# A change to a kernel

A Trainium2 kernel in Tile for eight cores. Each change is traced through the code before it is run; then its result is given, and at the end why.

## The inputs

From the reference program:

~~~python
kernel_name = 'mk_early_fusion_d1_tok_img768_r4_eb64e7'
~~~

The reference program's inputs, by name, type and shape, before any split over the cores:

~~~text
x: bfloat16 [32, 3, 64, 64]
txt: bfloat16 [32, 128, 192]
L0_tok_ln_gamma: bfloat16 [3840]
L0_tok_ln_beta: bfloat16 [3840]
L0_tok_W: bfloat16 [3840, 192]
L0_tok_b: bfloat16 [192]
L0_attn_W_Q: bfloat16 [12, 192, 64]
L0_attn_W_K: bfloat16 [12, 192, 64]
L0_attn_W_V: bfloat16 [12, 192, 64]
L0_attn_W_O: bfloat16 [768, 192]
L0_ffn_Wr: bfloat16 [192, 8]
L0_ffn_w1: bfloat16 [8, 192, 768]
L0_ffn_b1: bfloat16 [8, 768]
L0_ffn_w2: bfloat16 [8, 768, 192]
L0_ffn_b2: bfloat16 [8, 192]
~~~

## The kernel

This version passes the check below. Parts that the changes do not touch are left out, as marked.

~~~python
import numpy as np
import concourse.bass as bass
import concourse.tile as tile
from concourse import mybir
from concourse.libnrt import get_dma_mask_from_physical, logical_to_physical_core_id
F32 = mybir.dt.float32
BF = mybir.dt.bfloat16
FH = mybir.dt.float16
U32 = mybir.dt.uint32
ALU = mybir.AluOpType
ACTF = mybir.ActivationFunctionType
AX = mybir.AxisListType
C = 160
CAPACITY = 864
ZMIN, ZMAX, NKMAX = 1e-26, 1e26, float(C)
NH = 12
PAIRS = 6
def input_shard_spec():
    return {}
def _consts():
    p = np.arange(128)
    b, i = p // 32, p % 32
    ident = np.eye(128)
# ... lines 24 to 27 left out
    bgt = [np.tile((b[None, :] > k), (128, 1)) for k in range(3)]
# ... lines 29 to 35 left out
    iota1 = np.tile(np.arange(1, C + 1), (128, 1))
    iota640 = np.tile(np.arange(640), (128, 1))
# ... lines 38 to 47 left out
    chA = np.concatenate([ident, causal, wm.reshape(128, 324)], 1).astype(np.float16)
# ... lines 49 to 88 left out
def kernel(tc, ins, outs):
    nc = tc.nc
    out = outs[0]
    V, S, G, T = nc.vector, nc.scalar, nc.gpsimd, nc.tensor
    ET = mybir.EngineType
# ... lines 94 to 100 left out
    buf = nc.dram_tensor("gather_buf", [32, 144, 192], BF)
    from contextlib import ExitStack
    with ExitStack() as es:
# ... lines 104 to 106 left out
        pB = es.enter_context(tc.psum_pool(name="pB", bufs=3))
# ... lines 108 to 110 left out
        warm = sb.tile([128, 512], BF, name="warm")
        V.memset(warm[:], 0.0)
        dmy = sb.tile([128, 1], F32, name="dmy")
        V.memset(dmy[:], 0.0)
        D = early.tile([16, 3 * 18 * 64 + 2], BF, name="D")
        V.memset(D[:, 1:3457].rearrange("p (c r w) -> p c r w", c=3, w=64)[:, :, 0:18:17, :], 0.0)
        V.memset(D[:, 0:3458:3457], 0.0)
        Wq = [sb.tile([128, 2, 12, 64], BF, name="w" + nm) for nm in ("Q", "K", "V")]
        for w in Wq:
            V.memset(w[96:128].rearrange("p u h k -> p (u h k)").bitcast(F32), 0.0)
        chA = sb.tile([128, 580], FH, name="chA")
        chB = sb.tile([128, chB_np.shape[1]], FH, name="chB")
        cs = sb.tile([128, 64], F32, name="cs")
        cl = early.tile([128, 256], F32, name="cl")
        gb = early.tile([128, 2, 30], BF, name="gb")
        tokb = early.tile([128, 192], BF, name="tokb")
        wr = sb.tile([96, 2, 8], BF, name="wr")
        b2b = sb.tile([128, 8, 192], BF, name="b2b")
        b2r = sb.tile([128, 2, 192], BF, name="b2r")
        w1 = sb.tile([128, 2, 8, 768], BF, name="w1")
        w2 = sb.tile([128, 8, 3, 2, 192], BF, name="w2")
        wo = sb.tile([128, 3, 2, 192], BF, name="wo")
        bm = sb.tile([128, 128], FH, name="bm")
        with tc.manual_schedule(engines={ET.SP, ET.Activation, ET.Pool}):
            pid = nc.sync.partition_id()
            pidg = nc.gpsimd.partition_id()
            txt_sb = sb.tile([128, 4, 192], BF, name="txt_sb")
            nc.sync.dma_start(out=txt_sb[:], in_=ins["txt"].rearrange("(j r) s d -> r s j d", r=8)[bass.ds(pid, 1)].rearrange("r s j d -> (r s) j d"))
            tW = early.tile([128, 2, 15, 192], BF, name="tW")
            def load_w(eng, i, nm, u):
                eng.dma_start(out=Wq[i][0:96, u], in_=ins["L0_attn_W_" + nm].rearrange("h m k -> m h k")[96 * u:96 * u + 96])
# ... lines 142 to 159 left out
            Tt = early.tile([64, 3, 18, 18], BF, name="Tt")
# ... lines 161 to 186 left out
        def cbv(k):
            return chB[:, offs_c[k][0]:offs_c[k][1]]
        ident, causal, wmask = chA[:, 0:128], chA[:, 128:256], chA[0:64, 256:580]
        imgmask, strict, onesb = cbv("imgmask"), cbv("strict"), cbv("ones")
        bgt = [cbv("bgt%d" % k) for k in range(3)]
        selK = cbv("selK").rearrange("p (e k) -> p e k", k=2)
        selR, iota1, iota640 = cbv("selR"), cbv("iota1"), cbv("iota640")
# ... lines 194 to 197 left out
        h = sb.tile([128, 5, 192], F32, name="h")
        X1 = sb.tile([128, 5, 2, 128], FH, name="X1")
        X2 = sb.tile([128, 5, 256], FH, name="X2")
# ... lines 201 to 204 left out
        def halves(ap):
            return ap.rearrange("p (u k) -> p u k", u=2)
        def layernorm(src, dst, tag):
            n = len(src)
            st = wk.tile([128, n, 6], F32, tag="lnst" + tag)
            mv = wk.tile([128, n, 2], F32, tag="lnmv" + tag)
            rs = wk.tile([128, n], F32, tag="lnrs" + tag)
            for i in range(n):
                V.bn_stats(st[:, i, :], src[i])
            for i in range(n):
                V.bn_aggr(mv[:, i, :], st[:, i, :])
            S.activation(rs[:], mv[:, :, 1], ACTF.Ln, bias=epsc)
            S.activation(rs[:], rs[:], ACTF.Exp, scale=-0.5)
            for i in range(n):
                V.tensor_scalar(dst[i], halves(src[i]), mv[:, i, 0:1], rs[:, i:i + 1], ALU.subtract, ALU.mult)
        cnt_ev = [0]
        def evac(o, i, eng=None):
            if eng is None:
                cnt_ev[0] += 1
                eng = "v" if cnt_ev[0] % 2 else "s"
            if eng == "v":
                V.tensor_copy(o, i)
            else:
                S.activation(o, i, ACTF.Copy)
        xT = sb.tile([128, 2, 5, 128], FH, name="xT")
        def xpose(src, dst, k, eng):
            m = dst.shape[0]
            ps = pB.tile([m, 2, 128], FH, tag="b")
            for u in range(2):
                T.transpose(ps[:, u], src[:, k, u, 0:m], ident)
            evac(dst[:, :, k, :], ps[:], eng)
        mcm = tc.manual_schedule(engines={ET.PE, ET.Activation, ET.DVE, ET.Pool})
        mcm.__enter__()
        V.memset(X2[:, :, 224:225], 1.0)
        tG = early.tile([128, 2, 15, 128], BF, name="tG")
        G.memset(tG[:].rearrange("p h c (b i) -> p (h c) b i", b=4)[:, :, :, 16:32], 0.0)
        qT = sb.tile([128, 6, 5, 128], FH, name="qT")
        kT = sb.tile([128, 6, 5, 128], FH, name="kT")
        Vt = sb.tile([128, 5, 12, 65], FH, name="Vt")
        V.memset(Vt[:, :, :, 64:65], 1.0)
        PT = sb.tile([128, 6, 2, 4, 128], BF, name="PT")
        PX = sb.tile([128, 6, 2, 128], BF, name="PX")
        PI = sb.tile([128, 6, 2, 128], BF, name="PI")
        wps0 = pA.tile([128, 2, 512], F32, tag="a")
        for i in range(17):
            T.matmul(wps0[:, 0, :], warm[:, 0:128], warm[:], start=True, stop=True)
        imp = pC.tile([128, 512], F32, tag="c")
        ftgt = [imp[:, 384:512]]
        def fill(n, first=False):
            w = ftgt[0].shape[-1]
            for _ in range(max(n, n * 384 // w)):
                T.matmul(ftgt[0], warm[:, 0:128], warm[:, 0:w], start=first and _ == 0, stop=True, skip_group_check=True)
        layernorm([txt_sb[:, k, :] for k in range(4)], [X1[:, k, :, 0:96] for k in range(4)], "t")
        for k in range(4):
            xpose(X1, xT, k, "s")
        identb = early.tile([64, 64], BF, name="identb")
        V.tensor_copy(identb[:], ident[0:64, 0:64])
        V.tensor_copy(X2[:, :, 225:226], cs[:, 24:29].unsqueeze(2))
        def proj(i, t, eng=None):
            dst = (qT, kT)[i]
            ps = pB.tile([128, 4, 128], F32, tag="b")
            for u in range(2):
                T.matmul(ps[:], Wq[i][:, u, 2 * t:2 * t + 2, :], xT[:, u, 0:4, :], start=(u == 0), stop=(u == 1))
            evac(dst[:, t, 0:4, :], ps[:], eng or "vs"[i])
        sps = {}
        def smm(t):
            ps = pA.tile([128, 2, 4, 128], F32, tag="a")
            sps[t] = ps
            for b in range(4):
                for p in range(2):
                    pr = slice(64 * p, 64 * p + 64)
                    T.matmul(ps[:, p, b, :], kT[pr, t, b, :], qT[pr, t, b, :], start=True, stop=True)
        def sexp(t, eng):
            S.activation(PT[:, t], sps[t][:], ACTF.Exp, scale=0.125)
            eng.tensor_tensor(PT[:, t], PT[:, t], causal.unsqueeze(1).unsqueeze(1).to_broadcast([128, 2, 4, 128]), ALU.mult)
        def vproj(t, engs):
            for hf in range(2):
                ps = pB.tile([128, 6, 64], F32, tag="b")
                for u in range(2):
                    T.matmul(ps[:], xT[:, u, t, :], Wq[2][:, u, 6 * hf:6 * hf + 6, :], start=(u == 0), stop=(u == 1))
                evac(Vt[:, t, 6 * hf:6 * hf + 6, 0:64], ps[:], engs[hf])
        imp0 = imp[:, 384:512]
        edges = [Tt[:, c, 1:17, 1:17] for c in range(3)] + [Tt[:, :, 1:17, 0:18:17], Tt[:, :, 1:17, 1:17:15], Tt[:, :, 0:18:17, 1:17], Tt[:, :, 1:17:15, 1:17]]
        st = early.tile([64, 7, 6], F32, name="ist")
        stv = st[:].rearrange("p a (h k) -> p (a h) k", k=3)
        sm = early.tile([64, 8], F32, name="sm")
        scr = early.tile([64, 4, 14], F32, name="scr")
        offs = [(1, 1), (1, 0), (1, 2), (0, 1), (2, 1)]
        Tw = early.tile([64, 5, 3, 16, 16], BF, name="Tw")
# ... lines 294 to 296 left out
        irs = early.tile([128, 4], F32, name="irs")
        def istats():
            V.tensor_tensor(Tt[:], Tt[:], wmask.unsqueeze(1).to_broadcast([64, 3, 324]).rearrange("p c (r w) -> p c r w", r=18), ALU.mult)
            for i in range(7):
                V.bn_stats(st[:, i], edges[i])
            V.scalar_tensor_tensor(scr[:, 0], stv[:, :, 1], 1.0, wc14, ALU.mult, ALU.mult, accum_out=sm[:, 0:1])
            V.tensor_scalar(sm[:, 1:2], sm[:, 0:1], -1.0, None, ALU.mult)
        def ivar():
            V.tensor_scalar(scr[:, 1], stv[:, :, 1], sm[:, 0:1], None, ALU.subtract)
            V.scalar_tensor_tensor(scr[:, 2], stv[:, :, 2], 1.0, wv14, ALU.mult, ALU.mult, accum_out=sm[:, 2:3])
            V.tensor_tensor(scr[:, 3], scr[:, 1], wc14, ALU.mult)
            V.scalar_tensor_tensor(scr[:, 0], scr[:, 3], 1.0, scr[:, 1], ALU.mult, ALU.mult, accum_out=sm[:, 3:4])
            V.tensor_tensor(sm[:, 4:5], sm[:, 2:3], sm[:, 3:4], ALU.add)
        def irstd():
            T.matmul(Eps, Esel, sm[:, 4:5], start=False, stop=True, skip_group_check=True)
            S.activation(irs[:, 1:2], Eps, ACTF.Ln, bias=epsc)
            S.activation(irs[:, 1:2], irs[:, 1:2], ACTF.Exp, scale=-0.5)
        def window(s, eng):
            r0, c0 = offs[s]
            src = Tt[:, :, r0:r0 + 16, c0:c0 + 16]
            if eng == "s":
                S.activation(Tw[:, s], src, ACTF.Identity, bias=sm[:, 1:2])
            else:
                V.tensor_scalar(Tw[:, s], src, sm[:, 0:1], None, ALU.subtract)
        def wtrans(s):
            for hf in range(2):
                for c in range(3):
                    T.transpose(tps[:, hf, s * 3 + c, :], Tw[:, s, c, 8 * hf:8 * hf + 8, :].rearrange("p a b -> p (a b)"), identb[:])
        def gscale(hf):
            V.tensor_tensor(tG[:, hf].rearrange("p c (b i) -> p c b i", b=4)[:, :, :, 0:16], tps[:, hf, 0:15, :].rearrange("p c (b i) -> p c b i", b=4),
                            gv[:, hf].unsqueeze(2).unsqueeze(3).to_broadcast([128, 15, 4, 16]), ALU.mult)
        def amat(hf):
            for c5 in range(15):
                T.matmul(Aps, tG[:, hf, c5, :], tW[:, hf, c5, :], start=False, stop=(hf == 1 and c5 == 14), skip_group_check=True)
        def bmat():
            for n in range(30):
                hf, c5, q = n // 15, n % 15, n % 4
                T.matmul(Bps[32 * q:32 * q + 32, :], bv_[:, hf, c5:c5 + 1].to_broadcast([128, 32]), tW[:, hf, c5, :], start=(n < 4), stop=(n >= 26), skip_group_check=True, tile_position=(0, 32 * q))
        B4 = early.tile([128, 192], F32, name="B4")
        fill(1, True)
# ... lines 337 to 351 left out
        tps = pA.tile([128, 2, 16, 64], BF, tag="a")
# ... lines 353 to 357 left out
        Bt = pB.tile([128, 2, 192], F32, tag="b")
# ... lines 359 to 362 left out
        proj(1, 3, "s")
        T.matmul(imp2, selQ, B4[:], start=True, stop=True, skip_group_check=True)
        ivar()
        Bsb = early.tile([128, 192], F32, name="Bsb")
# ... lines 367 to 372 left out
        himg = sb.tile([128, 192], F32, name="himg")
        V.scalar_tensor_tensor(himg[:], Aps, irs[:, 1:2], Bsb[:], ALU.mult, ALU.add)
        proj(0, 4, "s")
        layernorm([himg[:]], [X1[:, 4, :, 0:96]], "i")
# ... lines 377 to 380 left out
        himh = sb.tile([128, 192], FH, name="himh")
        ps = imp0.bitcast(FH).rearrange("p (u q) -> p u q", u=2)
        for u in range(2):
            T.transpose(ps[:, u], X1[:, 4, u, :], ident)
        evac(xT[:, :, 4, :], ps, "v")
        proj(1, 5, "s")
        def img_proj(i, dst, eng):
            for g in range(2):
                ps = pB.tile([128, 3, 128], F32, tag="b")
                for k in range(3):
                    t = 3 * g + k
                    for u in range(2):
                        T.matmul(ps[:, k, :], Wq[i][:, u, 2 * t:2 * t + 2, :], xT[:, u, 4, :], start=(u == 0), stop=(u == 1))
                evac(dst[:, 3 * g:3 * g + 3, 4, :], ps[:], eng)
        def img_scores(g):
            ps = pA.tile([128, 2, 4, 128], F32, tag="a")
            for i in range(3):
                t = 3 * g + i
                for p in range(2):
                    pr = slice(64 * p, 64 * p + 64)
                    T.matmul(ps[:, p, i, :], kT[pr, t, 4, :], qT[pr, t, 4, :], start=True, stop=True)
            S.activation(PI[:, 3 * g:3 * g + 3].rearrange("p t u q -> p u t q"), ps[:, :, 0:3, :], ACTF.Exp, scale=0.125)
            V.tensor_tensor(PI[:, 3 * g:3 * g + 3], PI[:, 3 * g:3 * g + 3], imgmask.unsqueeze(1).unsqueeze(1).to_broadcast([128, 3, 2, 128]), ALU.mult)
        def cross_scores(g):
            ps = pA.tile([128, 2, 4, 128], F32, tag="a")
            for i in range(3):
                t = 3 * g + i
                for p in range(2):
                    pr = slice(64 * p, 64 * p + 64)
                    for b in range(4):
                        T.matmul(ps[32 * b:32 * b + 32, p, i, :], kT[pr, t, 4, 32 * b:32 * b + 32], qT[pr, t, b, :], start=True, stop=True)
            S.activation(PX[:, 3 * g:3 * g + 3].rearrange("p t u q -> p u t q"), ps[:, :, 0:3, :], ACTF.Exp, scale=0.125, bias=padbias)
        zr = sb.tile([128, 5, 12], F32, name="zr")
        attnT = sb.tile([128, 6, 5, 128], FH, name="attnT")
        x2T = sb.tile([96, 2, 5, 128], FH, name="x2T")
        mx = sb.tile([128, 5, 8], F32, name="mx")
        ix = sb.tile([128, 5, 8], U32, name="ix")
        oh1 = sb.tile([128, 5, 8], F32, name="oh1")
        mall = sb.tile([128, 5, 8], FH, name="mall")
        msel = sb.tile([128, 2, 4, 8], FH, name="msel")
        posm = sb.tile([128, 5, 8], F32, name="posm")
        O = sb.tile([128, 5, 8, C], FH, name="O")
        def obuild(t, es_, eng):
            for e in es_:
                if eng is S:
                    d2 = wk.tile([128, C], F32, tag="d2")
                    S.activation(d2[:], iota1, ACTF.Square, scale=-1.0, bias=posm[:, t, e:e + 1])
                    S.activation(O[:, t, e, :], d2[:], ACTF.Relu, scale=-1.0, bias=cs[:, 5:6])
                else:
                    eng.tensor_scalar(O[:, t, e, :], iota1, posm[:, t, e:e + 1], None, ALU.is_equal)
        ats, mvs, rss, ops_, avs = {}, {}, {}, {}, {}
        def a1(b):
            ps = pA.tile([128, 2, 512], F32, tag="a")
            for hd in range(NH):
                o = ps[:, hd // 6, (hd % 6) * 65:(hd % 6) * 65 + 65]
                l = PT[:, hd // 2, hd % 2, b, :] if b < 4 else PI[:, hd // 2, hd % 2, :]
                T.matmul(o, l, Vt[:, b, hd, :], start=(hd % 6 == 0), stop=(b == 4), skip_group_check=True)
            if b < 4:
                for hd in range(NH):
                    o = ps[:, hd // 6, (hd % 6) * 65:(hd % 6) * 65 + 65]
                    pr = slice(32 * b, 32 * b + 32)
                    T.matmul(o, PX[pr, hd // 2, hd % 2, :], Vt[pr, 4, hd, :], start=False, stop=True, skip_group_check=True, tile_position=(32 * b, 0))
            pv = ps[:, :, 0:390].rearrange("p u (k c) -> p u k c", c=65)
            zv = zr[:, b, :].rearrange("p (u k) -> p u k", u=2)
            avs[b] = (pv, zv)
        def norm(b):
            pv, zv = avs[b]
            V.reciprocal(zv, pv[:, :, :, 64])
            at = wk.tile([128, 2, 6, 64], FH, tag="at")
            V.tensor_tensor(at[:, :, 0:5], pv[:, :, 0:5, 0:64], zv[:, :, 0:5].unsqueeze(3).to_broadcast([128, 2, 5, 64]), ALU.mult)
            for u in range(2):
                S.activation(at[:, u, 5], pv[:, u, 5, 0:64], ACTF.Copy, scale=zv[:, u, 5:6])
            ats[b] = at
        def a2(b):
            tp = pB.tile([128, 6, 128], FH, tag="b")
            atv = ats[b][:].rearrange("p u k c -> p (u k c)").rearrange("p (t m k) -> p t k m", t=3, k=2)
            for t in range(6):
                T.transpose(tp[:, t, :], atv[:, t // 2, t % 2, :], ident)
            evac(attnT[:, :, b, :], tp[:], "s")
        def b1(b):
            op = pB.tile([128, 192], F32, tag="b")
            T.matmul(op[:], ident, (txt_sb[:, b, :] if b < 4 else himh[:]), start=True, stop=False)
            for t in range(6):
                T.matmul(op[:], attnT[:, t, b, :], wo[:, t // 2, t % 2, :], start=False, stop=(t == 5))
            ops_[b] = op
        def ln2(b):
            op = ops_[b]
            st = wk.tile([128, 6], F32, tag="lnst2")
            mv = wk.tile([128, 2], F32, tag="lnmv2")
            rs = wk.tile([128, 2], F32, tag="lnrs2")
            V.bn_stats(st[:], op[:])
            V.bn_aggr(mv[:], st[:])
            S.activation(rs[:, 0:1], mv[:, 1:2], ACTF.Ln, bias=epsc)
            S.activation(rs[:, 0:1], rs[:, 0:1], ACTF.Exp, scale=-0.5)
            mvs[b], rss[b] = mv, rs
        def nmr(b):
            V.scalar_tensor_tensor(rss[b][:, 1:2], mvs[b][:, 0:1], -1.0, rss[b][:, 0:1], ALU.mult, ALU.mult)
        def x2h(b):
            S.activation(X2v[:, b, :, 0:96], halves(ops_[b][:]), ACTF.Identity, scale=rss[b][:, 0:1], bias=rss[b][:, 1:2])
        def hcopy(b):
            S.activation(h[:, b, :], ops_[b][:], ACTF.Copy)
        def c1(b):
            xpose(X2v, x2T, b, "s")
        def c2(b, first=False):
            lp = rp[:, 0, b, :]
            T.matmul(lp, x2T[:, 0, b, :], wr[:, 0, :], start=first, stop=False, skip_group_check=True)
            T.matmul(lp, x2T[:, 1, b, :], wr[:, 1, :], start=False, stop=True, skip_group_check=True)
        lg = sb.tile([128, 5, 8], F32, name="lg")
        def router(b):
            lp = lg[:, b, :]
            V.tensor_copy(lp, rp[:, 0, b, :])
            V.max(mx[:, b, :], lp)
            V.max_index(ix[:, b, :], mx[:, b, :], lp)
            V.tensor_scalar(oh1[:, b, :], iota8, ix[:, b, 0:1], None, ALU.is_equal)
            V.scalar_tensor_tensor(mall[:, b, :], iota8, ix[:, b, 1:2], oh1[:, b, :], ALU.is_equal, ALU.add)
            if b == 4:
                V.tensor_scalar(mall[:, 4, :], mall[:, 4, :], valid, None, ALU.mult)
                for k, sel in ((0, le4), (1, sel4)):
                    V.tensor_tensor(msel[:, k], mall[:, 4, :].unsqueeze(1).to_broadcast([128, 4, 8]), sel.unsqueeze(2).to_broadcast([128, 4, 8]), ALU.mult)
        def dpos(b):
            pps = rp[:, 1, b, :]
            T.matmul(pps, strict, mall[:, b, :], start=False, stop=False, skip_group_check=True)
            if b == 4:
                for b1_ in range(3):
                    T.matmul(pps, bgt[b1_], mall[:, b1_, :], start=False, stop=(b1_ == 2), skip_group_check=True)
            else:
                for b1_ in range(b):
                    T.matmul(pps, onesb, mall[:, b1_, :], start=False, stop=False, skip_group_check=True)
                T.matmul(pps, onesb, msel[:, 0, b, :], start=False, stop=True, skip_group_check=True)
            V.scalar_tensor_tensor(posm[:, b, :], pps, 1.0, mall[:, b, :], ALU.add, ALU.mult)
        lg2 = sb.tile([128, 5, 8], F32, name="lg2")
        hsum = sb.tile([128, 5], F32, name="hsum")
        def wcols(t0, t1):
            n = t1 - t0
            G.tensor_tensor(hsum[:, t0:t1], mx[:, t0:t1, 0], mx[:, t0:t1, 1], ALU.add)
            G.tensor_tensor(lg2[:, t0:t1], lg[:, t0:t1], lg[:, t0:t1], ALU.add)
            G.tensor_tensor(X2[:, t0:t1, 226:234], lg2[:, t0:t1], hsum[:, t0:t1].unsqueeze(2).to_broadcast([128, n, 8]), ALU.subtract)
        GR = ((0, 3), (3, 3), (6, 2))
        gps = {}
        def gather(gi, d, ts):
            e0, n = GR[gi]
            ps = gps[gi, d]
            for t in ts:
                T.matmul(ps, X2v[:, t, d, :], O[:, t, e0:e0 + n, :], start=(t == 0), stop=(t == 3), skip_group_check=True)
        def gtile(pool, tag, nb):
            g = pool.tile([128, nb, 512], F32, tag=tag)
            return [g[:, i, :] for i in range(nb)]
# ... lines 528 to 538 left out
        rq = pC.tile([128, 512], F32, tag="c")
# ... lines 540 to 552 left out
        VE, PE_ = (0, 1, 3, 4, 6), (2, 5, 7)
# ... lines 554 to 597 left out
        def gbank(gi, d, bank):
            e0, n = GR[gi]
            gps[gi, d] = bank[:, 0:n * C].rearrange("p (e c) -> p e c", c=C)
# ... lines 601 to 612 left out
        for d in range(2):
            gbank(0, d, gtile(pB, "b", 1)[0])
        dpos(2)
        obuild(2, VE[:2], V)
# ... lines 617 to 625 left out
        for gd in ((2, 1), (0, 0), (0, 1)):
            gather(*gd, (0, 1))
        obuild(2, VE[2:], V)
        dpos(3)
        wcols(3, 5)
        S.preload_act_table(ACTF.Gelu)
        obuild(4, VE[:4], V)
        obuild(4, VE[4:], G)
        obuild(3, (0, 1, 2, 3, 4, 5, 6), V)
        obuild(3, (7,), G)
        for t in (2, 4):
            for gi in range(3):
                for d in range(2):
                    gather(gi, d, (t,))
        ecm.__exit__(None, None, None)
        late = es.enter_context(tc.sbuf_pool(name="late", bufs=1, reuse_waits="tile"))
        Xg = late.tile([128, 2, 8, C], FH, name="Xg")
        mcm.__exit__(None, None, None)
        mcm = tc.manual_schedule(engines={ET.PE, ET.Activation, ET.DVE})
        mcm.__enter__()
        cnt = sb.tile([128, 32], FH, name="cnt")
        call = sb.tile([1, 8, 32], FH, name="call")
        def allgather(dst, src, stream=None):
            with tc.collective(replica_groups=[list(range(8))], shared_outs=[dst], sems=1, stream=stream) as cc:
                (recv,) = cc.sems
                inc = cc.remote_dma_broadcast_einops(dst, src, remote_sem=recv, repeat="R p f -> S p R f")
                cc.wait_inc(recv, inc, acquire=[dst])
        def exchange_counts(stream=None):
            cps = pB.tile([128, 32], F32, tag="b")
            T.matmul(cps[:], onesb, mall[:, 0:4, :].rearrange("p b e -> p (b e)"), start=True, stop=False)
            T.matmul(cps[:], onesb, msel[:, 1].rearrange("p b e -> p (b e)"), start=False, stop=True)
            V.tensor_copy(cnt[:], cps[:])
            allgather(call[:], cnt[0:1], stream)
        exchange_counts()
        for gd in ((0, 0), (0, 1), (1, 0), (1, 1), (2, 0), (2, 1)):
            gather(*gd, (3,))
        for (gi, d), en in (((0, 0), "v"), ((0, 1), "s"), ((1, 0), "s"), ((2, 0), "v"), ((1, 1), "s"), ((2, 1), "v")):
            e0, n = GR[gi]
            evac(Xg[:, d, e0:e0 + n, :], gps[gi, d], en)
        XgR = late.tile([128, 8, 32], FH, name="XgR")
        hid = late.tile([128, 8, 6, C], FH, name="hid")
        Y = late.tile([128, 10, 192], FH, name="Y")
        OT = O[:].rearrange("p t e c -> p (t e c)").rearrange("p (x k) -> p x k", x=10)
        offx = sb.tile([1, 4, 8, 32], FH, name="offx")
        off = sb.tile([1, 4, 8], F32, name="off")
        o2 = sb.tile([1, 4, 8], F32, name="o2")
        nk1 = sb.tile([1, 8], F32, name="nk1")
        nkh = sb.tile([1, 8], FH, name="nkh")
        nk = sb.tile([128, 8], F32, name="nk")
        zok = sb.tile([128, 60], F32, name="zok")
        flg = sb.tile([128, 4], F32, name="flg")
        flf = sb.tile([128, 2], FH, name="flf")
        flh = sb.tile([1, 2], F32, name="flh")
        flall = sb.tile([1, 8, 2], F32, name="flall")
        fli = sb.tile([1, 1], mybir.dt.int32, name="fli")
        nkr = sb.tile([128, 2, 5], F32, name="nkr")
        wkp = sb.tile([128, 10], F32, name="wkp")
        wsg = sb.tile([128, 10], F32, name="wsg")
        wsl = sb.tile([128, 36], F32, name="wsl")
        wrr = sb.tile([128, 2, 5], F32, name="wrr")
        def ffn1(e):
            if e == 0:
                for u in range(2):
                    ps = pB.tile([128, 3, C], F32, tag="b")
                    for k in range(3):
                        hs = bass.ds(((3 * u + k) // 2) * 256 + (3 * u + k) % 2, 128, 2)
                        for d in range(2):
                            T.matmul(ps[:, k], w1[:, d, e, hs], Xg[:, d, e, :], start=(d == 0), stop=(d == 1))
                    S.activation(hid[:, e, 3 * u:3 * u + 3], ps[:], ACTF.Gelu)
                return
            ps = pA.tile([128, 2, 512], F32, tag="a")
            for ht in range(6):
                o = ps[:, ht // 3, (ht % 3) * C:(ht % 3) * C + C]
                hs = bass.ds((ht // 2) * 256 + ht % 2, 128, 2)
                T.matmul(o, w1[:, 0, e, hs], Xg[:, 0, e, :], start=True, stop=False)
                T.matmul(o, w1[:, 1, e, hs], Xg[:, 1, e, :], start=False, stop=True)
            S.activation(hid[:, e].rearrange("p (u k) c -> p u k c", u=2), ps[:, :, 0:3 * C].rearrange("p u (k c) -> p u k c", c=C), ACTF.Gelu)
        def slot_info():
            wps = pB.tile([128, 48], F32, tag="b")
            for e in range(8):
                T.matmul(wps[:, 2 * e:2 * e + 2], Xg[:, 1, e, 0:128], selK[:, e, :], start=(e == 0), stop=False, skip_group_check=True)
            for g in range(2):
                T.matmul(wps[:, 16 + 10 * g:26 + 10 * g], XgR[:, 4 * g:4 * g + 4, :].rearrange("p a b -> p (a b)"), selR, start=False, stop=(g == 1), skip_group_check=True)
            V.tensor_copy(wsl[:], wps[:, 0:36])
            for g in range(2):
                V.tensor_tensor(wrr[:, g, 0:4], wsl[:, 17 + 14 * g:21 + 14 * g], sel4, ALU.mult)
            V.tensor_reduce(wrr[:, :, 4], wrr[:, :, 0:4], AX.X, ALU.add)
            V.tensor_copy(wsg[:, 0:8], wsl[:, 1:16:2])
            V.tensor_copy(wsg[:, 8:10], wrr[:, :, 4])
        def slot_weights(n):
            S.activation(wsg[:, 0:n], wsg[:, 0:n], ACTF.Tanh, scale=0.5)
            V.tensor_scalar(wsg[:, 0:n], wsg[:, 0:n], 0.5, 0.5, ALU.mult, ALU.add)
        def kept_counts():
            callv = call[:].rearrange("p r (j e) -> p e r j", j=4)
            for j in range(4):
                V.tensor_tensor(offx[:, j].rearrange("p e (r j) -> p e r j", r=8), callv, bm[0:1, 32 * j:32 * j + 32].rearrange("p (r j) -> p r j", r=8).unsqueeze(1).to_broadcast([1, 8, 8, 4]), ALU.mult)
            V.tensor_reduce(off[:], offx[:], AX.X, ALU.add)
            V.tensor_tensor(o2[:], off[:], cnt[0:1].rearrange("p (j e) -> p j e", j=4), ALU.add)
            V.tensor_scalar(o2[:], o2[:], float(CAPACITY), None, ALU.min)
            V.tensor_scalar(off[:], off[:], float(CAPACITY), None, ALU.min)
            V.tensor_tensor(o2[:], o2[:], off[:], ALU.subtract)
            V.tensor_reduce(nk1[:], o2[:].rearrange("p j e -> p e j"), AX.X, ALU.add)
            V.tensor_copy(nkh[:], nk1[:])
        def nk_spread():
            nkp = pB.tile([128, 8], F32, tag="b")
            T.matmul(nkp[:], onesb[0:1], nkh[:], start=True, stop=True)
            V.tensor_copy(nk[:], nkp[:])
        hsp = late.tile([128, 2, 4, 192], BF, name="hsp")
        G.tensor_copy(hsp[:, 0], h[:, 0:4])
        G.tensor_tensor(hsp[:, 1], h[:, 0:4], hsp[:, 0], ALU.subtract)
        def ffn2(g, i):
            if i == 0:
                yp = pB.tile([128, 2, 192], F32, tag="b")
                yps[g] = yp
            e = 2 * g + i
            for ht in range(6):
                T.matmul(yps[g][:, i, :], hid[:, e, ht, 0:128], w2[:, e, ht // 2, ht % 2, :], start=(ht == 0), stop=(ht == 5))
            if i == 1:
                V.tensor_tensor(Y[:, 2 * g:2 * g + 2, :], yps[g][:], b2b[:, 2 * g:2 * g + 2, :], ALU.add)
        def scatter(xs):
            for x in xs:
                ti = wsl[:, 2 * x:2 * x + 1] if x < 8 else wsl[:, 16 + 10 * (x - 8):17 + 10 * (x - 8)]
                V.tensor_scalar(OT[:, x, :], iota640, ti, wkp[:, x:x + 1], ALU.is_equal, ALU.mult)
        yps = {}
        zf = zr[:].rearrange("p t h -> p (t h)")
        ffn1(0)
        ffn1(1)
        V.tensor_copy(XgR[:], Xg[:, 1, :, 128:160])
        V.tensor_scalar(zok[:], zf, ZMIN, None, ALU.is_ge)
        V.scalar_tensor_tensor(zok[:], zf, ZMAX, zok[:], ALU.is_le, ALU.mult, accum_out=flg[:, 0:1])
        V.tensor_scalar(flg[:, 1:2], flg[:, 0:1], 59.5, None, ALU.is_lt)
        kept_counts()
        ffn1(2)
        ffn1(3)
        slot_info()
        ffn1(4)
        nk_spread()
        ffn2(0, 0)
        ffn1(5)
        slot_weights(10)
        ffn2(0, 1)
        ffn1(6)
        V.tensor_tensor(nkr[:, :, 0:4], nk[:].rearrange("p (g e) -> p g e", g=2), sel4.unsqueeze(1).to_broadcast([128, 2, 4]), ALU.mult)
        V.tensor_reduce(nkr[:, :, 4], nkr[:, :, 0:4], AX.X, ALU.add)
        V.scalar_tensor_tensor(wkp[:, 0:8], nk[:], iota_p, wsg[:, 0:8], ALU.is_gt, ALU.mult)
        V.scalar_tensor_tensor(wkp[:, 8:10], nkr[:, :, 4], iota_r, wsg[:, 8:10], ALU.is_gt, ALU.mult)
        V.tensor_reduce(flg[:, 2:3], nk[:], AX.X, ALU.max)
        V.scalar_tensor_tensor(flg[:, 3:4], flg[:, 2:3], NKMAX, flg[:, 1:2], ALU.is_gt, ALU.add)
        V.tensor_scalar(flf[:], flg[:, 3:4].to_broadcast([128, 2]), 0.0, None, ALU.is_gt)
        ffn2(1, 0)
        ffn1(7)
        ffn2(1, 1)
        fps = pB.tile([128, 2], F32, tag="b")
        T.matmul(fps[:], onesb, flf[:], start=True, stop=True)
        V.tensor_copy(flh[:], fps[0:1])
        allgather(flall[:], flh[:])
        scatter(range(4))
        ffn2(2, 0)
        ffn2(2, 1)
        scatter(range(4, 10))
        ffn2(3, 0)
        ffn2(3, 1)
        Yr = pB.tile([128, 2, 192], F32, tag="b")
        for g in range(2):
            for ht in range(6):
                for q in range(4):
                    e = 4 * g + q
                    T.matmul(Yr[32 * q:32 * q + 32, g, :], hid[:, e, ht, 128:160], w2[:, e, ht // 2, ht % 2, :], start=(g == 0 and ht == 0), stop=(ht == 5), skip_group_check=True, tile_position=(0, 32 * q))
        V.tensor_tensor(Y[:, 8:10, :], Yr[:], b2r[:], ALU.add)
        fin = late.tile([128, 5, 192], BF, name="fin")
        for t in (4, 0, 1, 2, 3):
            fp = pB.tile([128, 192], F32, tag="b")
            for x in range(10):
                T.matmul(fp[:], OT[:, x, (bass.ds(t, 128, 4) if t < 4 else slice(512, 640))], Y[:, x, :], start=(x == 0), stop=(t == 4 and x == 9), skip_group_check=True)
            if t == 4:
                V.tensor_tensor(fin[:, t, :], fp[:], h[:, t, :], ALU.add)
                continue
            for k in range(2):
                for b in range(4):
                    T.matmul(fp[32 * b:32 * b + 32], chA[:, bass.ds(t, 32, 4)], hsp[:, k, b, :], start=False, stop=(k == 1), skip_group_check=True, tile_position=(0, 32 * b))
            evac(fin[:, t, :], fp[:], "sv"[t % 2])
        V.tensor_reduce(flg[0:1, 0:1], flall[:], AX.XY, ALU.add)
        V.tensor_scalar(fli[:], flg[0:1, 0:1], 0.5, None, ALU.is_gt)
        mcm.__exit__(None, None, None)
        rec = late.tile([128, 8, 4, 192], BF, name="rec")
        reci = late.tile([128, 8, 192], BF, name="reci")
        rv = [rec[:, :, 2 * k:2 * k + 2, :] for k in range(2)]
        ov = out[:, 16:144].rearrange("(b r) (q k j) d -> k b q r (j d)", b=4, k=2, j=2)
        with tc.collective(replica_groups=[list(range(8))], shared_outs=[rec[:], reci[:]], sems=3) as cc:
            sems = cc.sems
            for arm in tc.SwitchCoreId(engines=[ET.Pool, ET.SP], n=512):
                me = arm.logical % 8
                base = arm.logical - me
                phys = [logical_to_physical_core_id(base + r, arm.pa.node_id, trn_type="TRN2") for r in range(8)]
                masks = [get_dma_mask_from_physical(phys[r], phys[0]) for r in range(8)]
                total = sum(bin(m).count("1") for m in masks)
                def send(dst, src, sem):
                    cc.remote_dma(dst, src, remote_sem=sem, pid=phys[0] % 8, routing_id=arm.pa.rid, dma_engine_mask=masks[me])
                send(reci[:, me, :], fin[:, 4, :], sems[2])
                for j in range(4):
                    send(rec[:, me, j, :], fin[:, j, :], sems[j // 2])
                if me == 0:
                    cc.wait_inc(sems[2], total, acquire=[reci[:]])
                    for b in range(4):
                        nc.sync.dma_start(out=out[8 * b:8 * b + 8, 0:16].rearrange("r i d -> i r d"), in_=reci[32 * b:32 * b + 16])
                    for k in range(2):
                        cc.wait_inc(sems[k], 2 * total, acquire=[rv[k]])
                        for b in range(4):
                            nc.sync.dma_start(out=ov[k, b], in_=rv[k][32 * b:32 * b + 32].rearrange("q r j d -> q r (j d)"))
        flag = nc.values_load(fli[0:1, 0:1], min_val=0, max_val=1)
        with tc.If(flag > 0):
            smk = PT[:].rearrange("p t u b q -> p (t u b q)")[:, 0:2560].bitcast(F32).rearrange("p (t k) -> p t k", t=5)
            nc.sync.dma_start(out=PT[:].rearrange("p t u b q -> p (t u b q)")[:, 0:2560].bitcast(F32), in_=smask_d[:])
            for b in (4, 0, 1, 2, 3):
                kb = min(b, 3)
                at = wk.tile([128, 2, 6, 64], FH, tag="at")
                for hd in range(NH):
                    pr = slice(64 * (hd % 2), 64 * (hd % 2) + 64)
                    sp = pB.tile([128, 256], F32, tag="b")
                    T.matmul(sp[:, 0:128], qT[pr, hd // 2, b, :], kT[pr, hd // 2, 4, :], start=True, stop=True)
                    T.matmul(sp[:, 128:256], qT[pr, hd // 2, b, :], kT[pr, hd // 2, kb, :], start=True, stop=True)
                    ss = wk.tile([128, 256], F32, tag="ss")
                    V.tensor_tensor(ss[:], sp[:], smk[:, b], ALU.add)
                    mz = wk.tile([128, 4], F32, tag="mz")
                    V.tensor_reduce(mz[:, 0:1], ss[:], AX.X, ALU.max)
                    V.tensor_scalar(mz[:, 1:2], mz[:, 0:1], -0.125, None, ALU.mult)
                    S.activation(ss[:], ss[:], ACTF.Exp, scale=0.125, bias=mz[:, 1:2], accum_out=mz[:, 2:3])
                    V.reciprocal(mz[:, 3:4], mz[:, 2:3])
                    pn = wk.tile([128, 256], FH, tag="pn")
                    V.tensor_scalar(pn[:], ss[:], mz[:, 3:4], None, ALU.mult)
                    tp = pB.tile([128, 2, 128], FH, tag="b")
                    for u in range(2):
                        T.transpose(tp[:, u, :], pn[:, 128 * u:128 * u + 128], ident)
                    pt = wk.tile([128, 2, 128], FH, tag="pt")
                    V.tensor_copy(pt[:], tp[:])
                    op = pB.tile([128, 64], F32, tag="b")
                    T.matmul(op[:], pt[:, 0, :], Vt[:, 4, hd, 0:64], start=True, stop=False)
                    T.matmul(op[:], pt[:, 1, :], Vt[:, kb, hd, 0:64], start=False, stop=True)
                    V.tensor_copy(at[:, hd // 6, hd % 6, :], op[:])
                ats[b] = at
# ... lines 866 to 879 left out
            for blk in range(5):
                pb = wk.tile([128, 5, 8], F32, tag="pb")
                V.tensor_scalar(pb[:], posm[:], -128.0 * blk, None, ALU.add)
                for t in range(5):
                    for e in range(8):
                        V.tensor_scalar(O[:, t, e, 0:128], iota1[:, 0:128], pb[:, t, e:e + 1], None, ALU.is_equal)
                for d in range(2):
                    m = 128
                    ps = pA.tile([128, 2, 512], F32, tag="a")
# ... lines 889 to 892 left out
                wp_ = pB.tile([128, 16], F32, tag="b")
                for e in range(8):
                    T.matmul(wp_[:, 2 * e:2 * e + 2], Xg[:, 1, e, 0:128], selK[:, e, :], start=(e == 0), stop=(e == 7), skip_group_check=True)
                V.tensor_copy(wsl[:, 0:16], wp_[:])
                V.tensor_copy(wsg[:, 0:8], wsl[:, 1:16:2])
                slot_weights(8)
                V.scalar_tensor_tensor(wkp[:, 0:8], nk[:], cs[:, 24 + blk:25 + blk], wsg[:, 0:8], ALU.is_gt, ALU.mult)
                for e in range(8):
                    V.tensor_scalar(OT[:, e, :], iota640, wsl[:, 2 * e:2 * e + 1], wkp[:, e:e + 1], ALU.is_equal, ALU.mult)
                    ps = pA.tile([128, 2, 512], F32, tag="a")
                    for ht in range(6):
                        o = ps[:, ht // 3, (ht % 3) * 128:(ht % 3) * 128 + 128]
                        hs = bass.ds((ht // 2) * 256 + ht % 2, 128, 2)
                        T.matmul(o, w1[:, 0, e, hs], Xg[:, 0, e, 0:128], start=True, stop=False)
                        T.matmul(o, w1[:, 1, e, hs], Xg[:, 1, e, 0:128], start=False, stop=True)
                    S.activation(hid[:, e, :, 0:128].rearrange("p (u k) c -> p u k c", u=2), ps[:, :, 0:384].rearrange("p u (k c) -> p u k c", c=128), ACTF.Gelu)
                    yp = pB.tile([128, 192], F32, tag="b")
# ... lines 910 to 912 left out
                for t in range(5):
                    fp = pB.tile([128, 192], F32, tag="b")
                    for e in range(8):
                        T.matmul(fp[:], OT[:, e, 128 * t:128 * t + 128], Y[:, e, :], start=(e == 0), stop=(e == 7))
                    V.tensor_tensor(h[:, t, :], fp[:], h[:, t, :], ALU.add)
            V.tensor_copy(fin[:], h[:])
            every = hid[:].rearrange("p e k c -> p e (k c)").bitcast(BF)
            allgather(every, fin[:].rearrange("p t d -> p (t d)"), "slow")
            ev = every.rearrange("p r (t d) -> p r t d", t=5)
            for b in range(4):
                nc.sync.dma_start(out=out[8 * b:8 * b + 8, 16:144].rearrange("r s d -> s r d"), in_=ev[:, :, b, :])
                nc.sync.dma_start(out=out[8 * b:8 * b + 8, 0:16].rearrange("r i d -> i r d"), in_=ev[32 * b:32 * b + 16, :, 4, :])
~~~

## The check

Each version is built for the chip and then run in the instruction-level simulator with its race detector on. The run must end, and the outputs must be finite and agree with the reference within bounds. A version can fail by a data race, a semaphore race, a deadlock, NaN or inf, wrong values, a read of memory that it has not written, or a refusal by the build. The simulator fills memory that was never written with NaN and refuses most reads of bytes that still belong to an earlier tile. Tile gives a tile its slot at its first write; tiles of one tag take their slots in the order in which the code first writes them, while other ready work may be reordered; a deadlock over slots is found when the kernel is built.

## Change 1, to the kernel above

~~~diff
--- before.py
+++ after.py
@@ -641,7 +641,7 @@
         late = es.enter_context(tc.sbuf_pool(name="late", bufs=1, reuse_waits="tile"))
         Xg = late.tile([128, 2, 8, C], FH, name="Xg")
         mcm.__exit__(None, None, None)
-        mcm = tc.manual_schedule(engines={ET.PE, ET.Activation, ET.DVE})
+        mcm = tc.manual_schedule(engines={ET.PE, ET.Activation, ET.DVE, ET.Pool})
         mcm.__enter__()
         cnt = sb.tile([128, 32], FH, name="cnt")
         call = sb.tile([1, 8, 32], FH, name="call")
@@ -751,40 +751,35 @@
         ffn1(0)
         ffn1(1)
         V.tensor_copy(XgR[:], Xg[:, 1, :, 128:160])
-        V.tensor_scalar(zok[:], zf, ZMIN, None, ALU.is_ge)
-        V.scalar_tensor_tensor(zok[:], zf, ZMAX, zok[:], ALU.is_le, ALU.mult, accum_out=flg[:, 0:1])
-        V.tensor_scalar(flg[:, 1:2], flg[:, 0:1], 59.5, None, ALU.is_lt)
         kept_counts()
         ffn1(2)
         ffn1(3)
         slot_info()
         ffn1(4)
+        slot_weights(10)
         nk_spread()
-        ffn2(0, 0)
-        ffn1(5)
-        slot_weights(10)
-        ffn2(0, 1)
-        ffn1(6)
         V.tensor_tensor(nkr[:, :, 0:4], nk[:].rearrange("p (g e) -> p g e", g=2), sel4.unsqueeze(1).to_broadcast([128, 2, 4]), ALU.mult)
         V.tensor_reduce(nkr[:, :, 4], nkr[:, :, 0:4], AX.X, ALU.add)
         V.scalar_tensor_tensor(wkp[:, 0:8], nk[:], iota_p, wsg[:, 0:8], ALU.is_gt, ALU.mult)
         V.scalar_tensor_tensor(wkp[:, 8:10], nkr[:, :, 4], iota_r, wsg[:, 8:10], ALU.is_gt, ALU.mult)
+        ffn2(0, 0)
+        ffn1(5)
+        scatter(range(3))
+        ffn2(0, 1)
+        scatter(range(3, 6))
+        ffn1(6)
+        ffn2(1, 0)
+        ffn1(7)
+        ffn2(1, 1)
+        scatter(range(6, 10))
+        V.tensor_scalar(zok[:], zf, ZMIN, None, ALU.is_ge)
+        V.scalar_tensor_tensor(zok[:], zf, ZMAX, zok[:], ALU.is_le, ALU.mult, accum_out=flg[:, 0:1])
+        V.tensor_scalar(flg[:, 1:2], flg[:, 0:1], 59.5, None, ALU.is_lt)
         V.tensor_reduce(flg[:, 2:3], nk[:], AX.X, ALU.max)
         V.scalar_tensor_tensor(flg[:, 3:4], flg[:, 2:3], NKMAX, flg[:, 1:2], ALU.is_gt, ALU.add)
         V.tensor_scalar(flf[:], flg[:, 3:4].to_broadcast([128, 2]), 0.0, None, ALU.is_gt)
-        ffn2(1, 0)
-        ffn1(7)
-        ffn2(1, 1)
-        fps = pB.tile([128, 2], F32, tag="b")
-        T.matmul(fps[:], onesb, flf[:], start=True, stop=True)
-        V.tensor_copy(flh[:], fps[0:1])
-        allgather(flall[:], flh[:])
-        scatter(range(4))
         ffn2(2, 0)
         ffn2(2, 1)
-        scatter(range(4, 10))
-        ffn2(3, 0)
-        ffn2(3, 1)
         Yr = pB.tile([128, 2, 192], F32, tag="b")
         for g in range(2):
             for ht in range(6):
@@ -792,26 +787,30 @@
                     e = 4 * g + q
                     T.matmul(Yr[32 * q:32 * q + 32, g, :], hid[:, e, ht, 128:160], w2[:, e, ht // 2, ht % 2, :], start=(g == 0 and ht == 0), stop=(ht == 5), skip_group_check=True, tile_position=(0, 32 * q))
         V.tensor_tensor(Y[:, 8:10, :], Yr[:], b2r[:], ALU.add)
+        fps = pB.tile([128, 2], F32, tag="b")
+        T.matmul(fps[:], onesb, flf[:], start=True, stop=True)
+        V.tensor_copy(flh[:], fps[0:1])
+        allgather(flall[:], flh[:])
+        ffn2(3, 0)
+        ffn2(3, 1)
         fin = late.tile([128, 5, 192], BF, name="fin")
         for t in (4, 0, 1, 2, 3):
             fp = pB.tile([128, 192], F32, tag="b")
-            for x in range(10):
-                T.matmul(fp[:], OT[:, x, (bass.ds(t, 128, 4) if t < 4 else slice(512, 640))], Y[:, x, :], start=(x == 0), stop=(t == 4 and x == 9), skip_group_check=True)
+            for x in (0, 1, 2, 3, 4, 5, 8, 9, 6, 7):
+                o = OT[:, x, 128 * t:128 * t + 128]
+                T.matmul(fp[:], (o.rearrange("p (q j) -> p j q", j=4) if t < 4 else o), Y[:, x, :], start=(x == 0), stop=(t == 4 and x == 7))
             if t == 4:
                 V.tensor_tensor(fin[:, t, :], fp[:], h[:, t, :], ALU.add)
                 continue
             for k in range(2):
-                for b in range(4):
-                    T.matmul(fp[32 * b:32 * b + 32], chA[:, bass.ds(t, 32, 4)], hsp[:, k, b, :], start=False, stop=(k == 1), skip_group_check=True, tile_position=(0, 32 * b))
+                T.matmul(fp[:], ident.rearrange("p (q j) -> p j q", j=4), hsp[:, k, t, :], start=False, stop=(k == 1))
             evac(fin[:, t, :], fp[:], "sv"[t % 2])
         V.tensor_reduce(flg[0:1, 0:1], flall[:], AX.XY, ALU.add)
         V.tensor_scalar(fli[:], flg[0:1, 0:1], 0.5, None, ALU.is_gt)
         mcm.__exit__(None, None, None)
         rec = late.tile([128, 8, 4, 192], BF, name="rec")
         reci = late.tile([128, 8, 192], BF, name="reci")
-        rv = [rec[:, :, 2 * k:2 * k + 2, :] for k in range(2)]
-        ov = out[:, 16:144].rearrange("(b r) (q k j) d -> k b q r (j d)", b=4, k=2, j=2)
-        with tc.collective(replica_groups=[list(range(8))], shared_outs=[rec[:], reci[:]], sems=3) as cc:
+        with tc.collective(replica_groups=[list(range(8))], shared_outs=[rec[:], reci[:]], sems=5) as cc:
             sems = cc.sems
             for arm in tc.SwitchCoreId(engines=[ET.Pool, ET.SP], n=512):
                 me = arm.logical % 8
@@ -821,17 +820,18 @@
                 total = sum(bin(m).count("1") for m in masks)
                 def send(dst, src, sem):
                     cc.remote_dma(dst, src, remote_sem=sem, pid=phys[0] % 8, routing_id=arm.pa.rid, dma_engine_mask=masks[me])
-                send(reci[:, me, :], fin[:, 4, :], sems[2])
-                for j in range(4):
-                    send(rec[:, me, j, :], fin[:, j, :], sems[j // 2])
+                send(reci[:, me, :], fin[:, 4, :], sems[4])
+                for b in range(4):
+                    for j in range(4):
+                        send(rec[32 * b:32 * b + 32, me, j, :], fin[32 * j:32 * j + 32, b, :], sems[b])
                 if me == 0:
-                    cc.wait_inc(sems[2], total, acquire=[reci[:]])
+                    cc.wait_inc(sems[4], total, acquire=[reci[:]])
                     for b in range(4):
                         nc.sync.dma_start(out=out[8 * b:8 * b + 8, 0:16].rearrange("r i d -> i r d"), in_=reci[32 * b:32 * b + 16])
-                    for k in range(2):
-                        cc.wait_inc(sems[k], 2 * total, acquire=[rv[k]])
-                        for b in range(4):
-                            nc.sync.dma_start(out=ov[k, b], in_=rv[k][32 * b:32 * b + 32].rearrange("q r j d -> q r (j d)"))
+                    for b in range(4):
+                        rb = rec[32 * b:32 * b + 32]
+                        cc.wait_inc(sems[b], 4 * total, acquire=[rb])
+                        nc.sync.dma_start(out=out[8 * b:8 * b + 8, 16:144].rearrange("r (q j) d -> q r (j d)", j=4), in_=rb.rearrange("q r j d -> q r (j d)"))
         flag = nc.values_load(fli[0:1, 0:1], min_val=0, max_val=1)
         with tc.If(flag > 0):
             smk = PT[:].rearrange("p t u b q -> p (t u b q)")[:, 0:2560].bitcast(F32).rearrange("p (t k) -> p t k", t=5)
~~~

### Trace

**Step 1. The diff by hunk.**
- `manual_schedule` gains `ET.Pool`: Pool work in the region (`hsp` copies, Pool's part of the two `allgather` calls) follows code order.
- The `zok`/`flg[:, 1:2]` block moves behind the scatters; `slot_weights(10)` moves before `nk_spread()`; the `nkr`/`wkp` block moves ahead of `ffn2(0, 0)`.
- `scatter` is split 0-2, 3-5, 6-9 and runs earlier, writing `OT`, an alias of `O`.
- Order of tag "b" becomes nkp, yps0, yps1, yps2, Yr, fps, yps3, five `fp`.
- The final matmuls take a three-dimensional `lhsT`, a new x order and no `skip_group_check`; the residual is one 128-row matmul per k.
- `fin` changes layout; sends go from 4 to 16 plus `reci`; semaphores from 3 to 5; output DMAs change.

**Step 2. Pool in program order.** Can Pool block on something that needs a later Pool instruction? Pool meets the counts exchange, then `G.tensor_copy(hsp[:, 0], h[:, 0:4])` and the subtract, then the flag exchange. The counts exchange needs `cnt`, from `V.tensor_copy(cnt[:], cps[:])`, which needs `mall` and `msel`; all precede it. `hsp` needs `h` and space in `late`; neither depends on `flh`. The flag exchange needs `flh`, fed by `fps`, `flf`, `nk`, `call`, all upstream. Every core runs the same order, so no core's counts wait on a peer's flags. The `hsp` subtract reads what the preceding copy wrote, and Tile tracks that dependency. No cycle appears.

**Step 3. Moved scalars.** Who writes `wsg` before `wkp`? `slot_info()` writes `wsg[:, 0:8]` and `[:, 8:10]`, then `slot_weights(10)` applies Tanh and the affine step, then `wkp` reads it. `nk` is written by `nk_spread()` first, and `nkr[:, :, 0:4]` and `[:, :, 4]` precede `wkp[:, 8:10]`. So `wkp[:, 0:10]` is complete before `scatter(range(3))`. `ti` for x = 0 is `wsl[:, 0:1]`, for x = 8 column 16, for x = 9 column 26, within the copied 36. `zok` reads `zr`, which nothing here rewrites. `flg[:, 0:1]`, 1, 2 and 3 are produced in order before `flf`; the late write to `flg[0:1, 0:1]` comes after. Closed.

**Step 4. `OT` over `O`.** `O` holds 5*8*160 = 6400 elements per partition and `OT` 10*640 = 6400. Row x = 0 covers flat 0-639, i.e. t = 0, e 0-3; x = 9 covers 5760-6399. Could a scatter overwrite a selector still being gathered? The last gathers, `gather(*gd, (3,))`, stand before `Xg` is evacuated; `wsl` is computed from `Xg`, so all six groups feeding `Xg[:, 1]` are done, and Tile's tracked write-after-read covers the d = 0 groups as well. Closed.

**Step 5. PSUM slots.** Tag "b" has three slots. Before `ffn2(0, 0)`, nkp is released by the copy to `nk`. yps0 stays live through `ffn1(5)`, which uses pA. yps1 likewise spans `ffn1(7)`. Then yps2, Yr and fps take slots in turn; yps3 waits for the release of yps2, a DVE add. DVE code order is scatter 6-9, flags, add for g = 2, Yr add, `flh` copy, add for g = 3. PE order is g = 2, Yr, fps, g = 3. At each wait the awaited instruction is earlier on the other queue: `fps` waits for `flf`, issued before the g = 2 add. The fourth `fp` (t = 2) waits for the evacuation of t = 4, which precedes it. ACT's Tanh waits on `slot_info`, which waits on `kept_counts` and the exchange; none needs `ffn1(5)`. No deadlock over slots.

**Step 6. `Yr` and `Y`.** `Yr` reads `hid[:, e, ht, 128:160]` for all eight e; `ffn1(7)` precedes it. Each quadrant's first matmul has g = 0 and ht = 0 with start; by the Trainium skill's PSUM page the clear covers that quadrant of the bank, so g = 1's first write meets clear bits and overwrites. `Y[:, 8:10]` is now written before `Y[:, 6:8]`, and both before any `fp`.

**Step 7. Final matmuls.** For t = 0, `o` is columns 0-127 and `p (q j) -> p j q` gives column 32j+q = token 4q+j. Row 33 is j = 1, q = 1, token 5 of batch 0. The residual uses the same permutation of `ident`, so row 33 receives `hsp[5, k, 0, :]`: they agree. For t = 3 the base is 384, batch 3. For t = 4, `o` is 512-639 unpermuted, as before.

Is the `lhsT` legal? Its partition dimension is dim 0; the later dims are [1, 4] and [4, 32], 128 columns, steps inside the row, as the skill's SBUF page demands. Operands stay SBUF fp16; the `ident` with bf16 `hsp` pairing is not new.

Start is at x = 0, the first in the order (0..5, 8, 9, 6, 7). For t = 4 stop is at x = 7, the last; otherwise at k = 1. All matmuls of a group address the whole `fp[:]`, so one group is opened and closed once; dropping `skip_group_check` leaves nothing irregular to refuse. One start covers four quadrants of the bank. Closed.

**Step 8. Sends.** `fin[32j+q, b]` is token 4q+j of batch b. `send(rec[32 * b:32 * b + 32, me, j, :], fin[32 * j:32 * j + 32, b, :], sems[b])` moves [32, 192] to [32, 192] across partition offsets, which a DMA can address. First trip b = 0, j = 0: rows 0-31 to 0-31. Middle b = 2, j = 1: 32-63 to 64-95. Last b = 3, j = 3: 96-127 to 96-127. Destinations (b, me, j) are disjoint over all senders. Row volume is 128 + 16*32 = 640, equal to the earlier 5*128, so descriptor pressure does not visibly grow.

**Step 9. Semaphore counts.** One send from each of eight cores sums to `total`. `sems[4]` gets one per core: `total`. `sems[b]` gets four: `4 * total`, the value awaited. Only the full sum satisfies the wait, so partial completions in any order cannot pass it early. Five semaphores match indices 0-4.

**Step 10. Output DMAs.** `rb` is [32, 8, 4, 192], flattened to [32, 8, 768]. `out[8b:8b+8, 16:144]` as "r (q j) d -> q r (j d)" is [32, 8, 768]. Row q = 1, j = 1 lands on text position 5, matching step 7. Each `rb` is acquired on its own semaphore, which counts exactly the writes into those partitions. The image path only changes semaphore index. The fallback writes `fin` from `h` in its own layout and sends via `every`, so the new `fin` order does not reach it.

**Step 11. Weighing.** No fault was found. The riskiest new access is the partition-shifted send into `rec[32b:32b+32]` read after its own wait; `cc.wait_inc(sems[b], 4 * total, acquire=[rb])` closes it. Left-over risk is a builder rule for the strided `lhsT` or Pool in manual order around a collective. The forecast is a pass.

Verdict before the run: it passes the check (chance of passing: 82 in 100).

### Result

The version was refused by the build.

~~~text
AssertionError: matmul: the stationary operand (lhsT) lowers to [[6400, 128], [1, 4], [4, 32]], which must be a [K, M] pattern with exactly one free dimension (got 3 dims including the partition dim); slice or rearrange lhsT so its free dims merge (the compiler back end: "RHS AP can only have one free dimension")
~~~

## Trying a fix

The build refuses an `lhsT` of [[6400, 128], [1, 4], [4, 32]]. The 6400 is the row of `O`, 5*8*160, behind `OT`. The change's `o.rearrange("p (q j) -> p j q", j=4)` leaves 4 values of j at step 1 and 32 of q at step 4, which cannot merge into one free dimension. The first `t < 4` matmul, t = 0 and x = 0, raises it. The residual's `ident.rearrange` has the same two free dimensions and would be refused next. A repair must deliver column 32j+q for token 4q+j through one-dimensional operands. `scatter` can store `OT` in that order, since an operand of its `V.tensor_scalar` may have three free dimensions; this keeps the single 128-row matmul per x. The residual can take `bass.ds(j, 32, 4)` slices into quadrant j. Permuting the constant `iota640` instead would break the fallback.

~~~diff
--- before.py
+++ after.py
@@ -746,5 +746,6 @@
             for x in xs:
                 ti = wsl[:, 2 * x:2 * x + 1] if x < 8 else wsl[:, 16 + 10 * (x - 8):17 + 10 * (x - 8)]
-                V.tensor_scalar(OT[:, x, :], iota640, ti, wkp[:, x:x + 1], ALU.is_equal, ALU.mult)
+                V.tensor_scalar(OT[:, x, 0:512].rearrange("p (b j q) -> p b j q", j=4, q=32), iota640[:, 0:512].rearrange("p (b q j) -> p b j q", q=32, j=4), ti, wkp[:, x:x + 1], ALU.is_equal, ALU.mult)
+                V.tensor_scalar(OT[:, x, 512:640], iota640[:, 512:640], ti, wkp[:, x:x + 1], ALU.is_equal, ALU.mult)
         yps = {}
         zf = zr[:].rearrange("p t h -> p (t h)")
@@ -798,11 +799,11 @@
             fp = pB.tile([128, 192], F32, tag="b")
             for x in (0, 1, 2, 3, 4, 5, 8, 9, 6, 7):
-                o = OT[:, x, 128 * t:128 * t + 128]
-                T.matmul(fp[:], (o.rearrange("p (q j) -> p j q", j=4) if t < 4 else o), Y[:, x, :], start=(x == 0), stop=(t == 4 and x == 7))
+                T.matmul(fp[:], OT[:, x, 128 * t:128 * t + 128], Y[:, x, :], start=(x == 0), stop=(t == 4 and x == 7), skip_group_check=True)
             if t == 4:
                 V.tensor_tensor(fin[:, t, :], fp[:], h[:, t, :], ALU.add)
                 continue
             for k in range(2):
-                T.matmul(fp[:], ident.rearrange("p (q j) -> p j q", j=4), hsp[:, k, t, :], start=False, stop=(k == 1))
+                for j in range(4):
+                    T.matmul(fp[32 * j:32 * j + 32], chA[:, bass.ds(j, 32, 4)], hsp[:, k, t, :], start=False, stop=(k == 1), skip_group_check=True, tile_position=(0, 32 * j))
             evac(fin[:, t, :], fp[:], "sv"[t % 2])
         V.tensor_reduce(flg[0:1, 0:1], flall[:], AX.XY, ALU.add)
~~~

Every final `lhsT` now has one free dimension, and both terms put token 4q+j in row 32j+q. The x = 0 matmul starts all four quadrants before the residual adds to them. No tile or byte of memory is added. The two scatter writes cover all 640 columns, and the fallback keeps its own order. The main risk is what the early refusal hid: Pool in manual order, five semaphores, or the seventeen sends per core. Chance of passing: 77 in 100.

The patched version passed the check.

The run confirms that the patch cures the refusal and that the sends, five semaphores and Pool order pass this check; the patched version was not run on a chip. No hunk was tested alone. The patch gives up the residual's single matmul per k and the dropped `skip_group_check`: the residual is again eight quadrant matmuls per `t < 4`. A stored copy of `ident` with permuted columns would be another place to mend. Each `scatter` row now takes two Vector instructions.

## Why change 1 failed

The rule comes from the build's message: a matmul's stationary operand is a [K, M] pattern with exactly one free dimension. Two free dimensions merge only where the outer step equals the inner count times the inner step, and a transposed split never gives that here.

The kernel before the change was protected by `bass.ds(t, 128, 4)` and `bass.ds(t, 32, 4)`: one step, one free dimension each. The build refuses the version, so no program exists and nothing reaches a chip.

The trace in hindsight. Step 7 went wrong. It asked "Is the `lhsT` legal?" and answered that the steps stay inside the row, "as the skill's SBUF page demands". The rule taken from that page is about which partitions an operand reaches; how many free dimensions a stationary operand may have is a separate question. Having written the pattern out, the step did not try to merge it.

The printed kernel pointed the other way: `Wq[i][:, u, 2 * t:2 * t + 2, :]` merges into 128 contiguous columns, and `XgR` is flattened with `"p a b -> p (a b)"`. Step 11 mentioned "a builder rule for the strided `lhsT`" as left-over risk, yet nothing followed from it.

Step 4 also miscounted: three groups feed `Xg[:, 1]`, those with d = 1, and six is the count over both d; the tracked write-after-read covers the rest, so its conclusion does not change.

The row arithmetic in step 7 was right: the patched version keeps that permutation, moved into `scatter` for `OT` and into the quadrant slices for the residual. The semaphore and output mapping in steps 8 to 10 stands unaltered in the patched version.

To carry over. When a change puts a rearranged view into a matmul's stationary operand, write out its [step, count] pairs and check that the free dimensions merge into one. If they do not, as with a transposed split such as `p (q j) -> p j q`, this build refuses the operand.
